# A change to a kernel

A Trainium2 kernel in raw Bass. Each change is traced through the code before it is run; then its result is given, and at the end why.

## The inputs

The reference program's inputs, by name, type and shape:

~~~text
x: float32 [32, 256, 256]
ctx_1024: float32 [32, 77, 256]
mask_1xSxS2_ff0: float32 [1, 256, 77]
g_xattn: float32 [2]
g_ffn: float32 [2]
L0_xattn_kernel_q: float32 [1, 1, 256, 256]
L0_xattn_kernel_k: float32 [1, 1, 256, 256]
L0_xattn_kernel_v: float32 [1, 1, 256, 256]
L0_xattn_bias_q: float32 [256]
L0_xattn_bias_k: float32 [256]
L0_xattn_bias_v: float32 [256]
L0_ffn_k0: bool [512, 1024]
L0_ffn_k1: bool [1024, 1024]
L0_ffn_k2: bool [1024, 256]
L0_ffn_s0: float32 []
L0_ffn_s1: float32 []
L0_ffn_s2: float32 []
L1_xattn_Wq: float32 [256, 256]
L1_xattn_Wkv: float32 [32, 256]
L1_xattn_Wc: float32 [256, 256]
L1_ffn_gate_w: float32 [256, 64]
L1_ffn_shared_gate_w: float32 [256, 1]
L1_ffn_shared_gate_up_w: float32 [256, 1024]
L1_ffn_shared_down_w: float32 [512, 256]
L1_ffn_expert_gate_up_w: float32 [64, 256, 256]
L1_ffn_expert_down_w: float32 [64, 128, 256]
~~~

## The kernel

This version passes the check below. Parts that the changes do not touch are left out, as marked.

~~~python
from contextlib import ExitStack
import numpy as np
import concourse.bass as bass
from concourse import mybir
F32 = mybir.dt.float32
F16 = mybir.dt.float16
BF16 = mybir.dt.bfloat16
I32 = mybir.dt.int32
U32 = mybir.dt.uint32
U8 = mybir.dt.uint8
ALU = mybir.AluOpType
ACT = mybir.ActivationFunctionType
AX = mybir.AxisListType.X
P = 128
NB, S, D = 32, 256, 256
S2 = 77
T2, C2 = S // P, D // P
F = 1024
FK = F // P
H, DH = 16, 16
HC = P // DH
HB = HC // 2
PH = 2
HP = HC // PH
Q4 = P // 4
VW = DH + 1
E, IE, IS, CAP, TOPK = 64, 128, 512, 128, 8
SK = IS // P
NT = NB * S
XR = D + E
TW = XR + 1
EPS = 1e-5
WS = 64.0
HS = 1.0 / 32
# ... lines 35 to 41 stand in the diff
    return slice(mine[0], mine[-1] + 1), PARTS[mine[0]][1], PARTS[mine[-1]][1]
def w(eng, sem, value):
    if isinstance(value, int) and value <= 0:
        return
    eng.wait_ge(sem, value)
class Many:
    def __init__(self, sem, per):
        self.sem, self.per = sem, per
    def nth(self, j, b):
        return b * self.per + j + 1
class Steps:
    def __init__(self, eng, sem, per):
        self.eng, self.sem, self.per = eng, sem, per
# ... lines 55 to 64 left out
def build(nc, x, ctxT, maskT, g_xattn, g_ffn, wq0, wk0, wv0, bq0, bk0, bv0, k0, k1, k2, s0, s1, s2,
          wqT1, wkvT1, wcT1, gates_w, sgu_w, sdown_w, e_wts, out, table):
    es = ExitStack()
    with es:
        def sb(name, shape, dt=F32):
            return es.enter_context(nc.sbuf_tensor(name, shape, dt))
        def sem(name):
            return es.enter_context(nc.semaphore(name))
        def sems(name, n):
            return [sem(f"{name}{i}") for i in range(n)]
        def many(name, per):
            return Many(sem(name), per)
        bank = [es.enter_context(nc.psum_tensor(f"bank{i}", [P, 512], F32)) for i in range(2)]
        ps_lg = es.enter_context(nc.psum_tensor("ps_lg", [P, 2, 512], F32))
        ps_pt0 = es.enter_context(nc.psum_tensor("ps_pt0", [P, 512], F32))
        ps_m = es.enter_context(nc.psum_tensor("ps_m", [P, 512], F32))
        ps_tr = es.enter_context(nc.psum_tensor("ps_tr", [P, 512], F32))
        ps_yo = es.enter_context(nc.psum_tensor("ps_yo", [P, 512], F32))
# ... lines 83 to 86 left out
        def turned(k):
            return ps_pt[k % 2][:, 0:len(TURNED[k % 2]) * P].rearrange("p (c n) -> p c n", n=P)
        def two(ap):
            return ap[:, :].rearrange("p (a n) -> p a n", a=2)
        ident = sb("ident", [P, P])
# ... lines 92 to 160 left out
        cx_h, cx_l = sb("cx_h", [P, C2, S2], F16), sb("cx_l", [P, C2, S2], F16)
        kr_h, kr_m, kr_x = (sb(name, [P, S2], F16) for name in ("kr_h", "kr_m", "kr_x"))
        lowpart = sb("lowpart", [P, 1], F16)
        kst = sb("kst", [P, PH, S2], F16)
        qst = sb("qst", [P, C2, HP, S], F16)
        vpc = sb("vpc", [S2, DH])
        qp_h, qp_l = sb("qp_h", [P, C2, S], F16), sb("qp_l", [P, C2, S], F16)
# ... lines 168 to 170 left out
        hot = sb("hot", [P, T2, S2], F16)
        cnt = sb("cnt", [S2, 1])
        vc = sb("vc", [S2, DH])
# ... lines 174 to 180 stand in the diff
        at_h, at_l = sb("at_h", [P, C2, S], F16), sb("at_l", [P, C2, S], F16)
# ... lines 182 to 189 stand in the diff
        ltm = sb("ltm", [P, T2])
        ex = sb("ex", [P, T2, E])
        e8 = sb("e8", [P, T2, 8])
# ... lines 193 to 195 left out
        chosen = sb("chosen", [P, T2, E], F16)
# ... lines 197 to 220 left out
        consts2 = sem("consts2")
# ... lines 222 to 236 left out
        q_rdy, q_ev, s_rdy, s_ev, l_ok = sem("q_rdy"), sem("q_ev"), sem("s_rdy"), sem("s_ev"), sem("l_ok")
        sv_rdy, sv_ev, x1_ok = sem("sv_rdy"), sem("sv_ev"), sem("x1_ok")
        l0_rdy, l0_hi, l0_lo = (many(n, FK // 2) for n in ("l0_rdy", "l0_hi", "l0_lo"))
# ... lines 240 to 251 stand in the diff
        av_dve = sem("av_dve")
        wc_rdy, x3_ok = sem("wc_rdy"), sem("x3_ok")
        rt_rdy, rt_max, rt_exp, rt_dve, ch_ok = (sem(n) for n in ("rt_rdy", "rt_max", "rt_exp", "rt_dve", "ch_ok"))
        cp_rdy, pos_ev, slots_ok, scattered, xr_out = (sem(n) for n in ("cp_rdy", "pos_ev", "slots_ok", "scattered", "xr_out"))
        gu_rdy, gu_th, gu_ac, gu_dve = many("gu_rdy", 4), many("gu_th", 4), many("gu_ac", 4), sem("gu_dve")
        ac_hi, ac_lo = many("ac_hi", 4), many("ac_lo", 4)
# ... lines 258 to 273 left out
        def on(b):
            return not isinstance(b, int) or 0 <= b < NB
# ... lines 276 to 304 left out
        block = es.enter_context(nc.Block())
        @block.sync
        def _(sp):
# ... lines 308 to 320 left out
            def pass_rows(b):
                sp.wait_ge(ch_ok, b + 1)
                sp.wait_ge(ln_nm[3], 2 * b + 2)
                if written(b)[0] is xs:
                    w(sp, scattered, 16 * T2 * TOPK * b)
                sp.dma_start(written(b)[0][:, :, 0:XR], xr[:, :, :]).then_inc(xr_out, 16)
            def store_x4(b):
                sp.wait_ge(x4_ok, b + 1)
                sp.dma_start(out[bass.ds(b * S, S)].rearrange("(t p) n -> p t n", p=P), x4[:, :, :]).then_inc(x4_out, 16)
# ... lines 330 to 335 left out
            for dst, src in small:
                sp.dma_start(dst, src.partition_broadcast(P)).then_inc(small_dma, 16)
            sp.dma_start(bqk[:, 0, :], bq0).then_inc(small_dma, 16)
            sp.dma_start(bqk[:, 1, :], bk0).then_inc(small_dma, 16)
            sp.dma_start(mT[:, :], maskT).then_inc(small_dma, 16)
            for k in range(3):
# ... lines 342 to 348 stand in the diff
                sp.dma_start(table[es.start * CAP:es.stop * CAP].rearrange("(e c) n -> c e n", c=CAP),
                             xg[1][:, :].unsqueeze(1).to_broadcast([P, len(es), TW])).then_inc(table_dma, 16)
            sp.wait_ge(bools_ok, 1)
# ... lines 352 to 354 left out
            sp.wait_ge(bools_ok, 2)
# ... lines 356 to 411 left out
        def _(pool):
# ... lines 413 to 427 left out
            g.affine_select(out=headmask[:, :], in_=headmask[:, :], compare_op=ALU.is_gt, fill=0.0,
                            base=DH, pattern=[[DH, HC]], channel_multiplier=-1).then_inc(consts2, 1)
            pool.wait_ge(consts2, 9)
            g.tensor_tensor(halfmask[:, :], headmask[:, 0:HB], headmask[:, HB:HC], ALU.add).then_inc(consts2, 1)
            pool.wait_ge(consts2, 10)
            g.tensor_tensor(pairmask[:, :], halfmask[:, 0:PH], halfmask[:, PH:HB], ALU.add).then_inc(consts2, 1)
            g.iota(iota_k[:, :], pattern=[[1, S2]], base=0, channel_multiplier=0,
                   allow_small_or_imprecise_dtypes=True).then_inc(consts2, 1)
            g.iota(ebase[:, :], pattern=[[-CAP, E]], base=NT, channel_multiplier=0,
                   allow_small_or_imprecise_dtypes=True).then_inc(consts2, 1)
            g.iota(tokf[:, :], pattern=[[P, T2]], base=-S, channel_multiplier=1,
                   allow_small_or_imprecise_dtypes=True).then_inc(consts2, 1)
            g.iota(spare[:, :], pattern=[[CAP, 2]], base=NT + CAP, channel_multiplier=1,
                   allow_small_or_imprecise_dtypes=True).then_inc(consts2, 1)
            g.memset(ones16[:, :], 1.0).then_inc(consts2, 1)
            g.memset(pad_in[:, :], 0.0).then_inc(consts2, 1)
            g.memset(minushalf[:, :], -0.5).then_inc(consts2, 1)
            g.memset(carry[:, :], 0.0).then_inc(consts2, 1)
            g.memset(ctx_h[:, :, :], 0.0).then_inc(consts2, 1)
            g.memset(ctx_l[:, :, :], 0.0).then_inc(consts2, 1)
            for rows in xg:
# ... lines 449 to 461 stand in the diff
                pool.wait_ge(ctx_in, 16 * b + 16)
                w(pool, v_rdy, b)
                w(pool, cx_ok, 2 * b)
# ... lines 465 to 467 left out
                g.tensor_tensor(ctx_l[:, :, 0:S2], ctx[:, :, :], ctx_h[:, :, 0:S2], ALU.subtract).then_inc(ctx_split, 1)
            def take_ctx(b):
# ... lines 470 to 472 left out
                g.tensor_copy(cx_h[:, :, :], ctx_h[:, :, 0:S2]).then_inc(cx_ok, 1)
                g.tensor_copy(cx_l[:, :, :], ctx_l[:, :, 0:S2]).then_inc(cx_ok, 1)
# ... lines 475 to 481 stand in the diff
                g.tensor_copy(kr_h[:, :], kr32[:, :]).then_inc(kr_hi, 1)
                pool.wait_ge(kr_hi, 2 * b + 2)
                g.tensor_tensor(kr_m[:, :], kr_h[:, :], lowpart[:, 0:1].to_broadcast([P, S2]), ALU.mult).then_inc(kb_ok, 1)
                pool.wait_ge(kb_ok, 3 * b + 1)
                g.tensor_tensor(kr_x[:, :], kr32[:, :], kr_m[:, :], ALU.subtract).then_inc(handoff, 1)
                pool.wait_ge(handoff, b + 1)
                n = 3 * Q4
                g.tensor_tensor(kst[0:n, :, :], kr_x[0:n, :].unsqueeze(1).to_broadcast([n, PH, S2]),
                                pairmask[0:n, :].unsqueeze(2).to_broadcast([n, PH, S2]), ALU.mult).then_inc(kb_ok, 2)
            GROUPS = {"a": range(0, 2), "b": range(2, 3), "c": range(3, 4), "d": range(4, 6), "e": range(6, 7), "f": range(7, 8),
                      "g": range(8, 9), "h": range(9, 10), "i": range(10, 12), "j": range(12, 14), "k": range(14, T2 * TOPK)}
            def scatter(b, group):
# ... lines 494 to 497 left out
                paced = {"b": (tr_rdy[4], b + 2), "f": (gu_rdy.sem, gu_rdy.nth(2, b + 1)), "g": (l0_rdy.sem, l0_rdy.nth(0, b + 3)),
                         "h": (l0_rdy.sem, l0_rdy.nth(1, b + 3)), "j": (lg_rdy.sem, lg_rdy.nth(0, b + 2)),
                         "k": (pt_rdy.sem, pt_rdy.nth(0, b + 2))}
# ... lines 501 to 524 left out
            def ln_norm(b):
# ... lines 526 to 529 left out
                for t in range(T2):
                    last = g.tensor_scalar(xn[0][:, t, :], x0[:, t, :], rs[0][:, t:t + 1], nb[0][:, t:t + 1], ALU.mult, ALU.add)
# ... lines 532 to 584 left out
            def add_out(e, u):
# ... lines 586 to 589 left out
                g.indirect_dma_start(
                    out=out, out_offset=bass.IndirectOffsetOnAxis(ap=aid[u][:, 0:1], axis=0),
                    in_=ey[u][:, :], in_offset=None, bounds_check=NT + 3 * CAP - 1, oob_is_err=False,
                    compute_op=ALU.add).then_inc(e_out[u % 2], 16)
# ... lines 594 to 596 left out
        @block.scalar
        def _(act):
            a = nc.scalar
            def split_high(ks):
                for k in ks:
                    src, landed, hi, lo = splits[k]
                    act.wait_ge(split_in[k], 16)
                    if hi is None:
                        for h in range(HC):
                            last = a.activation(wkr_h[:, :, h * DH:(h + 1) * DH], landed, ACT.Copy, scale=WS)
                        last.then_inc(setup_hi, 1)
# ... lines 608 to 614 stand in the diff
                    w(act, xr_out, 16 * b)
                for t in range(T2):
                    a.activation(dst[:, t, 0:D], src[:, t, :], ACT.Identity, bias=nb[i][:, t:t + 1],
                                 scale=rs[i][:, t:t + 1]).then_inc(ln_nm[i], 1)
            def tr_high(i, b, dst):
                act.wait_ge(tr_rdy[i], b + 1)
                a.activation(dst[:, :, :], two(ps_turned[i]), ACT.Copy).then_inc(tr_hi[i], 1)
            def a_kv(b):
# ... lines 623 to 627 left out
                a.activation(kr32[:, :], ps_lg[:, 0, 2 * P:2 * P + S2], ACT.Copy, scale=1 / (WS * float(np.sqrt(DH)))).then_inc(kp_ev, 1)
            def a_vals(b):
                act.wait_ge(v_ev, b + 1)
                a.activation(vp32[:, :], ps_pt0[0:S2, D:VN], ACT.Copy, scale=1 / WS).then_inc(vp_ev, 1)
# ... lines 632 to 638 left out
            def a_s(b):
                act.wait_ge(s_rdy, b + 1)
                w(act, l_ok, b)
                a.activation(s32[:, :], ps_lg[0:S2, 0, 0:S], ACT.Relu, scale=1 / 16.0).then_inc(s_ev, 1)
            def a_sv(b):
                act.wait_ge(sv_rdy, b + 1)
                w(act, x1_ok, b)
                a.activation(o32[:, :, :], ps_lg[:, 1, :].rearrange("p (t n) -> p t n", t=T2), ACT.Relu).then_inc(sv_ev, 1)
            def b_l0(j, b):
# ... lines 648 to 650 left out
                a.activation(h0_h[:, 2 * j:2 * j + 2, :], two(bank[j % 2]), ACT.Relu).then_inc(l0_hi.sem, 1)
            def b_l1(j, b):
                act.wait_ge(l1_rdy.sem, l1_rdy.nth(j, b))
                w(act, l2_rdy, b)
                a.activation(h1_h[:, 2 * j:2 * j + 2, :], two(bank[j % 2]), ACT.Relu).then_inc(l1_hi.sem, 1)
# ... lines 656 to 669 stand in the diff
                blocks = TURNED[k % 2]
                a.activation(pt_h[:, blocks.start:blocks.stop, :], turned(k), ACT.Copy).then_inc(pt_hi_ok.sem, 1)
            def c_vb(b):
                act.wait_ge(vb_rdy, b + 1)
                a.activation(vb[:, :, :, :].rearrange("p s a n -> p (s a n)"), ps_tr[:, 0:len(PARTS) * 2 * VW], ACT.Copy).then_inc(vb_ok, 1)
            def d_route(b):
                act.wait_ge(rt_max, b + 1)
                w(act, ch_ok, b)
                w(act, x4_ok, b)
                for t in range(T2):
                    a.activation(ex[:, t, :], ps_pt0[:, t * (E + 1):t * (E + 1) + E], ACT.Exp, bias=ltm[:, t:t + 1], scale=1 / WS)
                a.activation(sgt[:, :], ps_pt0[:, 0:T2 * (E + 1)].rearrange("p (t n) -> p t n", t=T2)[:, :, E],
# ... lines 682 to 689 stand in the diff
                a.activation(ac_h[:, j, :], ac[:, j, :], ACT.Copy).then_inc(ac_hi.sem, 1)
            def first(n):
# ... lines 692 to 702 left out
                if on(n):
                    b_l0(1, n)
# ... lines 705 to 732 stand in the diff
                m, c = n + 1, n - 1
                if on(m):
                    a_q(m)
                    a_kv(m)
                if on(n):
                    b_l1(2, n)
# ... lines 739 to 828 left out
        def _(pe):
            mm = nc.tensor.matmul
# ... lines 831 to 858 left out
            def a_kv(b):
                pe.wait_ge(ctx_split, b + 1)
                for m in range(C2):
                    three(ps_lg[:, 0, m * P:m * P + S2],
                          [(wk_h[:, c, m * P:(m + 1) * P], wk_l[:, c, m * P:(m + 1) * P], ctx_h[:, c, 0:S2], ctx_l[:, c, 0:S2]) for c in range(C2)])
                three(ps_lg[:, 0, 2 * P:2 * P + S2],
                      [(wkr_h[:, c, :], wkr_l[:, c, :], ctx_h[:, c, 0:S2], ctx_l[:, c, 0:S2]) for c in range(C2)]).then_inc(kv_rdy, 1)
            def a_vals(b):
                w(pe, pt_lo_ok.sem, pt_lo_ok.nth(6, b - 2))
                three(ps_pt0[:, 0:VN],
                      [(ctx_h[:, c, :], ctx_l[:, c, :], wv_h[:, c, :], wv_l[:, c, :]) for c in range(C2)]).then_inc(v_rdy, 1)
            def feature_major(dst, wh, wl, xh, xl):
                for m in range(C2):
                    ins = three(dst[:, m, :],
# ... lines 873 to 879 stand in the diff
                pe.wait_ge(kp_ev, b + 1)
                pe.wait_ge(q_ev, b + 1)
                for c in range(C2):
                    ins = mm(ps_lg[0:S2, 0, 0:S], kp32[:, c, :], q32[:, c, :], start=(c == 0), stop=(c == C2 - 1))
                ins.then_inc(s_rdy, 1)
            def a_sv(b):
                pe.wait_ge(l_ok, b + 1)
                pe.wait_ge(vr_ev, b + 1)
                for t in range(T2):
                    ins = mm(ps_lg[:, 1, t * D:(t + 1) * D], l32[:, t * P:(t + 1) * P], v32r[:, :], start=True, stop=True)
                ins.then_inc(sv_rdy, 1)
            def b_l0(j, b):
                if j == 0:
# ... lines 893 to 895 left out
                    w(pe, gu_ac.sem, gu_ac.nth(2, b - 2))
                elif j == 1:
                    w(pe, gu_ac.sem, gu_ac.nth(3, b - 2))
# ... lines 899 to 904 left out
            def b_l1(m, b):
                j = m // 2
                if m == 0 and isinstance(b, int) and b == 0:
                    pe.wait_ge(bools_ok, 2)
                if m % 2 == 0:
                    if j < 2:
                        pe.wait_ge(l0_lo.sem, l0_lo.nth(j + 2, b))
                        pe.wait_ge(l0_lo.sem, l0_lo.nth(3, b))
                    else:
                        pe.wait_ge(l1_lo.sem, l1_lo.nth(j - 2, b))
                for i, hp in enumerate((h0_h, h0_l)):
                    for k in range(FK):
                        ins = mm(two(bank[j % 2])[:, m % 2, :], wb1[:, k, m * P:(m + 1) * P], hp[:, k, :],
                                 start=(i == 0 and k == 0), stop=(i == 1 and k == FK - 1))
                if m % 2:
                    ins.then_inc(l1_rdy.sem, 1)
# ... lines 921 to 938 left out
            def c_am(b):
                pe.wait_ge(qp_lo, b + 1)
                pe.wait_ge(cx_ok, 2 * b + 2)
                for t in range(T2):
                    tt = slice(t * P, (t + 1) * P)
                    ins = three(ps_tr[:, t * S2:(t + 1) * S2],
                                [(qp_h[:, c, tt], qp_l[:, c, tt], cx_h[:, c, :], cx_l[:, c, :]) for c in range(C2)])
                ins.then_inc(am_rdy, 1)
            def c_cnt(b):
                pe.wait_ge(hot_ok, b + 1)
                for t in range(T2):
                    mm(ps_tr[:, 2 * P:2 * P + S2], ones16[:, :], hot[:, t, :], start=(t == 0), stop=(t == T2 - 1))
# ... lines 951 to 973 stand in the diff
                    w(pe, rt_exp, b)
# ... lines 975 to 981 stand in the diff
                for i, (k, h, at) in enumerate(PARTS):
                    ins = mm(ps_tr[:, i * 2 * VW:(i + 1) * 2 * VW], wide[:, P - at:2 * P - at], vc2[:, :, :].rearrange("p a n -> p (a n)"),
                             start=True, stop=True)
                ins.then_inc(vb_rdy, 1)
            def c_av(r, b):
                pe.wait_ge(pt_lo_ok.sem, pt_lo_ok.nth(2 * r, b))
                pe.wait_ge(pt_lo_ok.sem, pt_lo_ok.nth(2 * r + 1, b))
                if r == 0:
                    pe.wait_ge(vb_ok, b + 1)
                else:
                    pe.wait_ge(av_ev.sem, av_ev.nth(r - 1, b))
                for k in range(PC):
                    mine, h0, h1 = parts_of(k)
                    for half, pt in enumerate((pt_h, pt_h, pt_l)):
                        ins = mm(ps_m[:, h0 * VW:(h1 + 1) * VW], pt[:, k, :], vb[:, mine, half % 2, :],
                                 start=(k == 0 and half == 0), stop=(k == PC - 1 and half == 2), skip_group_check=True)
                ins.then_inc(av_rdy.sem, 1)
            def c_att(b):
                w(pe, pos_ev, b)
                pe.wait_ge(av_ev.sem, av_ev.nth(3, b))
                for t in range(T2):
                    for c in range(C2):
                        ins = nc.tensor.transpose(two(ps_tr)[:, c, t * P:(t + 1) * P], att[:, t, c * P:(c + 1) * P], ident[:, :])
                ins.then_inc(tr_rdy[4], 1)
            def token_major(dst, xh, xl, wh, wl, kk):
                for t in range(T2):
                    tt = slice(t * P, (t + 1) * P)
                    ins = three(dst[:, t, :], [(xh[:, c, tt], xl[:, c, tt], wh[:, c, :], wl[:, c, :]) for c in range(kk)])
# ... lines 1010 to 1013 left out
            def d_route(b):
                pe.wait_ge(tr_lo[3], b + 1)
                if isinstance(b, int):
                    pe.wait_ge(pt_lo_ok.sem, pt_lo_ok.nth(6, b))
# ... lines 1018 to 1048 left out
            def d_dn(t, b):
                w(pe, x2_ok, b + 2 if not isinstance(b, int) else min(b + 2, NB))
                tt = slice(t * P, (t + 1) * P)
# ... lines 1052 to 1058 left out
            def first(n):
# ... lines 1060 to 1075 left out
                if on(d):
                    d_dn(1, d)
                if on(n):
# ... lines 1079 to 1116 stand in the diff
                m, c = n + 1, n - 1
                if on(m):
                    a_q(m)
# ... lines 1120 to 1156 left out
            def last_batch(b):
# ... lines 1158 to 1163 left out
                d_gu(1, b)
                d_cp(b)
                d_gu(2, b)
# ... lines 1167 to 1173 stand in the diff
            pe.wait_ge(setup_lo, 10)
            body(1)
            body(2)
# ... lines 1177 to 1184 left out
            pe.wait_ge(gu_ac.sem, gu_ac.nth(3, NB - 1))
# ... lines 1186 to 1230 left out
        def _(dve):
# ... lines 1232 to 1237 left out
            def split_low(ks):
                for k in ks:
                    src, landed, hi, lo = splits[k]
                    dve.wait_ge(setup_hi, k + 1)
                    if hi is None:
                        for h in range(HC):
                            hs = slice(h * DH, (h + 1) * DH)
                            last = v.scalar_tensor_tensor(wkr_l[:, :, hs], landed, WS, wkr_h[:, :, hs], ALU.mult, ALU.subtract)
# ... lines 1246 to 1287 left out
            def ln_sums(i, b, src, made, each=1):
# ... lines 1289 to 1291 left out
                for t in range(T2):
                    last = v.bn_stats(stats[i][:, t, :], src[:, t, :])
                ln_chain[i].did(last)
            def ln_moments(i):
# ... lines 1296 to 1298 left out
                for t in range(T2):
                    last = v.bn_aggr(mv[i][:, t, :], stats[i][:, t, :])
# ... lines 1301 to 1322 left out
            def a_x1(b):
# ... lines 1324 to 1326 left out
                v.scalar_tensor_tensor(x1[:, :, :], o32[:, :, :], G0X, x0[:, :, :], ALU.mult, ALU.add).then_inc(x1_ok, 1)
            def b_lo(hi, lo, hh, hl, j, b):
                dve.wait_ge(hi.sem, hi.nth(j, b))
                v.scalar_tensor_tensor(hl[:, 2 * j:2 * j + 2, :], two(bank[j % 2]), 0.0, hh[:, 2 * j:2 * j + 2, :],
                                       ALU.max, ALU.subtract).then_inc(lo.sem, 1)
            def b_l0(j, b):
                b_lo(l0_hi, l0_lo, h0_h, h0_l, j, b)
            def b_l1(j, b):
                b_lo(l1_hi, l1_lo, h1_h, h1_l, j, b)
            def b_x2(b):
# ... lines 1337 to 1339 left out
                w(dve, ln_nm[2], 2 * b)
                v.scalar_tensor_tensor(x2[:, :, :], two(ps_yo), F0, x1_kept[:, :, :], ALU.mult, ALU.add).then_inc(x2_ok, 1)
# ... lines 1342 to 1354 stand in the diff
                cch.start(b)
                plain(1)
                for t in range(T2):
                    last = v.max(am8[:, t, :], ps_tr[:, t * S2:(t + 1) * S2])
                cch.did(last)
                cch.wait()
                plain(2)
                for t in range(T2):
                    last = v.max_index(ami[:, t, :], am8[:, t, :], ps_tr[:, t * S2:(t + 1) * S2])
                cch.did(last)
# ... lines 1365 to 1367 left out
                for t in range(T2):
                    last = v.tensor_scalar(hot[:, t, :], iota_k[:, :], amf[:, t:t + 1], None, ALU.is_equal)
                last.then_inc(hot_ok, 1)
            def c_counts(b):
                dve.wait_ge(cnt_rdy, b + 1)
# ... lines 1373 to 1378 stand in the diff
                v.tensor_copy(vc2[:, 0, DH:VW], cnt[:, :])
                dve.wait_ge(handoff, b + 1)
                cch.did(v.tensor_scalar(vc[:, :], vpc[:, :], cnt[:, 0:1], None, ALU.mult))
                cch.wait()
                v.tensor_copy(vc2[:, 0, 0:DH], vc[:, :]).then_inc(av_dve, 1)
# ... lines 1384 to 1403 stand in the diff
                dve.wait_ge(av_dve, 5 * b + r + 2)
                v.tensor_tensor(att[:, t, c * P:(c + 1) * P].rearrange("p (h n) -> p h n", n=DH), av[:, :, 0:DH],
                                rden[:, :].unsqueeze(2).to_broadcast([P, HC, DH]), ALU.mult).then_inc(av_ev.sem, 1)
            def c_x3(b):
                dve.wait_ge(wc_rdy, b + 1)
                w(dve, x4_ok, b)
                v.scalar_tensor_tensor(x3[:, :, :], two(ps_m), G1X, x2[:, :, :], ALU.mult, ALU.add).then_inc(x3_ok, 1)
            def d_max(b):
                dve.wait_ge(rt_rdy, b + 1)
                plain(3)
                for t in range(T2):
                    last = v.max(lt8[:, t, :], ps_pt0[:, t * (E + 1):t * (E + 1) + E])
                last.then_inc(lt_ok, 1)
                dve.wait_ge(lt_ok, b + 1)
                v.tensor_scalar(ltm[:, :], lt8[:, :, 0], -1 / WS, None, ALU.mult).then_inc(rt_max, 1)
            def d_choose(b):
# ... lines 1420 to 1422 left out
                for t in range(T2):
                    last = v.max(e8[:, t, :], ex[:, t, :])
# ... lines 1425 to 1427 left out
                for t in range(T2):
                    last = v.match_replace(erp[:, t, :], e8[:, t, :], ex[:, t, :], -1.0)
# ... lines 1430 to 1436 left out
                for t in range(T2):
                    last = v.scalar_tensor_tensor(xr[:, t, D:XR], ex[:, t, :], er8[:, t:t + 1], chosen[:, t, :], ALU.mult, ALU.mult)
                last.then_inc(ch_ok, 1)
            def d_pos(b):
# ... lines 1441 to 1444 left out
                v.tensor_tensor(carry[:, :], ps_tr[:, T2 * E:(T2 + 1) * E], carry[:, :], ALU.add).then_inc(pos_ev, 1)
            def d_slots(b):
# ... lines 1447 to 1452 left out
                rch.did(v.tensor_tensor(val[:, :, :], key[:, :, :], kept[:, :, :], ALU.mult))
                rch.wait()
                plain(6)
                for t in range(T2):
                    last = v.max(v8[:, t, :], val[:, t, :])
                rch.did(last)
                rch.did(v.tensor_scalar(tokf[:, :], tokf[:, :], float(S), None, ALU.add))
                rch.wait()
                v.tensor_copy(rows[:, :, XR], tokf[:, :]).then_inc(tok_ok, 1)
                v.tensor_scalar(slots[:, :, :], v8[:, :, :], -1.0, float(NT), ALU.mult, ALU.add).then_inc(slots_ok, 1)
                rch.end()
# ... lines 1464 to 1472 stand in the diff
            def d_x4(b):
                dve.wait_ge(dn_rdy, b + 1)
                dve.wait_ge(rt_exp, b + 1)
                w(dve, x4_out, 16 * b)
                v.tensor_scalar(sgc[:, :], sgt[:, :], 1.0, G1F, ALU.add, ALU.mult).then_inc(sg_ok, 1)
                dve.wait_ge(sg_ok, b + 1)
                for t in range(T2):
                    last = v.scalar_tensor_tensor(x4[:, t, :], two(ps_yo)[:, t, :], sgc[:, t:t + 1], x3[:, t, :], ALU.mult, ALU.add)
                last.then_inc(x4_ok, 1)
            def first(n):
# ... lines 1483 to 1501 left out
                    b_l0(2, n)
                if on(n):
# ... lines 1504 to 1542 stand in the diff
            def second(n):
                m, c = n + 1, n - 1
                if on(c):
                    c_norm(3, c)
                if on(n):
                    b_l1(1, n)
                if on(m):
                    a_v(m)
                if on(n):
                    b_l1(2, n)
# ... lines 1553 to 1607 left out
                d_ac(3, b)
                d_x4(b)
# ... lines 1610 to 1616 stand in the diff
            a_v(0)
            a_l(0)
# ... lines 1619 to 1707 left out
~~~

## The check

Each version is built for the chip and then run in the instruction-level simulator with its race detector on. The run must end, and the outputs must be finite and agree with the reference within bounds. A version can fail by a data race, a semaphore race, a deadlock, NaN or inf, wrong values, a read of memory that it has not written, or a refusal by the build. The simulator fills memory that was never written with NaN and refuses most reads of bytes that still belong to an earlier tile. The race detector takes semaphore waits and drains, with what follows from them, as order. Queue order serves between TensorE's matmuls and transposes, except in the row-tile case below; on another engine it does not order a compute instruction's write after an earlier compute instruction's read, whatever the distance. It also counts as data races, when nothing orders them, two engines on one PSUM bank and 32-partition quadrant, reads included; two matmuls from different row tiles of one tiling mode into one bank and quadrant; and two Pool instructions in which different Q7 cores both read or both write the same 16 partitions, the cores being counted from each operand's start partition. A wait on an engine's compute instruction covers its earlier compute instructions. Most reads of SBUF or PSUM bytes last written under another tensor's name are refused, padding included.

## Change 1, to the kernel above

~~~diff
--- before.py
+++ after.py
@@ -35,7 +35,7 @@
 FAR = 61440.0
 XD = 4
 PC = -(-HC * S2 // P)
-TURNED = [range(0, 3), range(3, PC)]
+TURNED = [range(0, 2), range(2, PC)]
 PARTS = [(k, h, h * S2 - k * P) for k in range(PC) for h in range(HC) if -S2 < h * S2 - k * P < P]
 def parts_of(k):
     mine = [i for i, part in enumerate(PARTS) if part[0] == k]
@@ -174,7 +174,7 @@
         vc2 = sb("vc2", [S2, 2, VW], F16)
         vb = sb("vb", [P, len(PARTS), 2, VW], F16)
         rmax = [sb(f"rmax{i}", [P, HC]) for i in range(2)]
-        p32 = sb("p32", [P, PC * P])
+        p32 = [sb(f"p32_{i}", [P, PC * P]) for i in range(2)]
         pt_h, pt_l = sb("pt_h", [P, PC, P], F16), sb("pt_l", [P, PC, P], F16)
         rden = sb("rden", [P, HC])
         att = sb("att", [P, T2, D])
@@ -182,8 +182,8 @@
         x3 = sb("x3", [P, T2, D])
         xr = sb("xr", [P, T2, XR])
         xs = sb("xs", [P, T2, TW])
-        th = sb("th", [P, IS // P, S])
-        ga = sb("ga", [P, 4, S])
+        th = sb("th", [P, 2, S])
+        ga = sb("ga", [P, 2, S])
         ac = sb("ac", [P, SK, S])
         ac_h, ac_l = sb("ac_h", [P, SK, S], F16), sb("ac_l", [P, SK, S], F16)
         lt8 = sb("lt8", [P, T2, 8])
@@ -240,12 +240,12 @@
         l1_rdy, l1_hi, l1_lo = (many(n, FK // 2) for n in ("l1_rdy", "l1_hi", "l1_lo"))
         l2_rdy, x2_ok = sem("l2_rdy"), sem("x2_ok")
         lt_ok, sg_ok = sem("lt_ok"), sem("sg_ok")
-        cx_ok, kr_hi, qst_ok = sem("cx_ok"), sem("kr_hi"), sem("qst_ok")
+        cx_ok, kr_hi, qst_ok, qst_a = sem("cx_ok"), sem("kr_hi"), sem("qst_ok"), sem("qst_a")
         handoff, kb_ok, ctx_hi = sem("handoff"), sem("kb_ok"), sem("ctx_hi")
         qp_rdy, qp_hi, qp_lo = sem("qp_rdy"), sem("qp_hi"), sem("qp_lo")
         am_rdy, hot_ok, c_dve = sem("am_rdy"), sem("hot_ok"), sem("c_dve")
         cnt_rdy, mrow_ok, vc_ok = sem("cnt_rdy"), sem("mrow_ok"), sem("vc_ok")
-        lg_rdy, z_ok, p_ok = (many(n, 4) for n in ("lg_rdy", "z_ok", "p_ok"))
+        lg_rdy, z_ok, p_ok = (many(n, 8) for n in ("lg_rdy", "z_ok", "p_ok"))
         pt_rdy, pt_hi_ok, pt_lo_ok = (many(n, 8) for n in ("pt_rdy", "pt_hi_ok", "pt_lo_ok"))
         vb_rdy, vb_ok = sem("vb_rdy"), sem("vb_ok")
         av_rdy, av_ev = many("av_rdy", 4), many("av_ev", 4)
@@ -342,7 +342,7 @@
                 load_bools(k)
             for k in FOR_C:
                 load_split(k)
-            sp.wait_ge(consts2, 31)
+            sp.wait_ge(consts2, 32)
             for k in range(3):
                 sp.dma_start(out[NT + k * CAP:NT + (k + 1) * CAP], xg[0][:, 0:D]).then_inc(table_dma, 16)
             def clear_table(es):
@@ -449,13 +449,14 @@
                 g.memset(rows[:, 0:XR], 0.0).then_inc(consts2, 1)
             g.memset(xg[1][:, XR:TW], float(NT)).then_inc(consts2, 1)
             g.memset(vc2[:, :, :], 0.0).then_inc(consts2, 1)
-            g.memset(p32[:, HC * S2:PC * P], 0.0).then_inc(consts2, 1)
+            for probs in p32:
+                g.memset(probs[:, HC * S2:PC * P], 0.0).then_inc(consts2, 1)
             g.memset(lowpart[:, :], 1.0).then_inc(consts2, 1)
-            pool.wait_ge(consts2, 29)
+            pool.wait_ge(consts2, 30)
             g.affine_select(out=lowpart[:, :], in_=lowpart[:, :], compare_op=ALU.is_ge, fill=0.0,
                             base=-2 * Q4, pattern=[[0, 1]], channel_multiplier=1).then_inc(consts2, 1)
             g.memset(pool_pad[:, :], 0.0).then_inc(consts2, 1)
-            pool.wait_ge(consts2, 31)
+            pool.wait_ge(consts2, 32)
             def plain(site):
                 return g.tensor_tensor(pool_pad[:, site:site + 1], pad_in[:, :], pad_in[:, :], ALU.mult)
             def split_ctx(b):
@@ -475,7 +476,7 @@
             def take_keys(b):
                 pool.wait_ge(kp_ev, b + 1)
                 pool.wait_ge(vp_ev, b + 1)
-                w(pool, lg_rdy.sem, lg_rdy.nth(3, b - 1))
+                w(pool, lg_rdy.sem, lg_rdy.nth(7, b - 1))
                 w(pool, vc_ok, b)
                 plain(1)
                 g.tensor_copy(vpc[:, :], vp32[:, :]).then_inc(kr_hi, 1)
@@ -608,7 +609,7 @@
                     else:
                         a.activation(hi, landed, ACT.Copy, scale=WS).then_inc(setup_hi, 1)
             split_high(FOR_A)
-            act.wait_ge(consts2, 31)
+            act.wait_ge(consts2, 32)
             def ln_norm(i, b, src, dst):
                 act.wait_ge(ln_cf[i], b + 1)
                 if i == 3:
@@ -656,14 +657,21 @@
             def c_qp(b):
                 act.wait_ge(qp_rdy, b + 1)
                 a.activation(qp_h[:, :, :], two(ps_m), ACT.Copy, scale=1 / WS).then_inc(qp_hi, 1)
-            def c_exp(r, b):
-                act.wait_ge(z_ok.sem, z_ok.nth(r, b))
-                if r:
-                    act.wait_ge(pt_rdy.sem, pt_rdy.nth(2 * r - 1, b))
+            def c_stack(b):
+                act.wait_ge(qp_hi, b + 1)
+                w(act, lg_rdy.sem, lg_rdy.nth(7, b - 1))
+                for p in range(HP):
+                    last = a.activation(qst[2 * Q4:3 * Q4, :, p, :], qp_h[p * Q4:(p + 1) * Q4, :, :], ACT.Copy)
+                last.then_inc(qst_a, 1)
+            def c_exp(i, b):
+                r, g_ = divmod(i, 2)
+                act.wait_ge(z_ok.sem, z_ok.nth(i, b))
+                if r > 1:
+                    act.wait_ge(pt_rdy.sem, pt_rdy.nth(2 * r - 3, b))
                 else:
-                    w(act, pt_rdy.sem, pt_rdy.nth(7, b - 1))
-                for h in range(HC):
-                    ins = a.activation(p32[:, h * S2:(h + 1) * S2], ps_lg[:, h // HB, h % HB * S2:(h % HB + 1) * S2], ACT.Exp, bias=rmax[r % 2][:, h:h + 1])
+                    w(act, pt_rdy.sem, pt_rdy.nth(2 * r + 5, b - 1))
+                for h in range(g_ * HB, (g_ + 1) * HB):
+                    ins = a.activation(p32[r % 2][:, h * S2:(h + 1) * S2], ps_lg[:, g_, h % HB * S2:(h % HB + 1) * S2], ACT.Exp, bias=rmax[r % 2][:, h:h + 1])
                 ins.then_inc(p_ok.sem, 1)
             def c_pt(k, b):
                 act.wait_ge(pt_rdy.sem, pt_rdy.nth(k, b))
@@ -682,8 +690,11 @@
                              ACT.Tanh, scale=0.5 / WS).then_inc(rt_exp, 1)
             def d_gu(j, b):
                 act.wait_ge(gu_rdy.sem, gu_rdy.nth(j, b))
-                w(act, gu_ac.sem, gu_ac.nth(j, b - 1))
-                a.activation(th[:, j, :], bank[j % 2][:, 0:S], ACT.Tanh, scale=0.5 / WS).then_inc(gu_th.sem, 1)
+                if j < 2:
+                    w(act, gu_ac.sem, gu_ac.nth(j + 2, b - 1))
+                else:
+                    act.wait_ge(gu_ac.sem, gu_ac.nth(j - 2, b))
+                a.activation(th[:, j % 2, :], bank[j % 2][:, 0:S], ACT.Tanh, scale=0.5 / WS).then_inc(gu_th.sem, 1)
             def d_ac(j, b):
                 act.wait_ge(gu_ac.sem, gu_ac.nth(j, b))
                 w(act, dn_rdy, b)
@@ -705,28 +716,35 @@
                     b_l0(2, n)
                 if on(d):
                     d_route(d)
+                if on(c):
+                    c_stack(c)
                 if on(n):
                     b_l0(3, n)
                 if on(c):
                     c_exp(0, c)
+                    c_exp(1, c)
                     c_vb(c)
+                if on(n):
+                    b_l1(0, n)
+                if on(c):
                     c_pt(0, c)
+                    c_exp(2, c)
                     c_pt(1, c)
-                    c_exp(1, c)
+                    c_exp(3, c)
                 if on(m):
                     tr_high(0, m, xt_h[0])
-                if on(n):
-                    b_l1(0, n)
                 if on(c):
                     c_pt(2, c)
+                    c_exp(4, c)
                     c_pt(3, c)
-                    c_exp(2, c)
+                    c_exp(5, c)
+                if on(n):
+                    b_l1(1, n)
+                if on(c):
                     c_pt(4, c)
+                    c_exp(6, c)
                     c_pt(5, c)
-                if on(n):
-                    b_l1(1, n)
-                if on(c):
-                    c_exp(3, c)
+                    c_exp(7, c)
                     c_pt(6, c)
                     c_pt(7, c)
             def second(n):
@@ -873,7 +891,7 @@
                                 [(wh[:, c, m * P:(m + 1) * P], wl[:, c, m * P:(m + 1) * P], xh[:, c, :], xl[:, c, :]) for c in range(C2)])
                 return ins
             def a_q(b):
-                w(pe, p_ok.sem, p_ok.nth(3, b - 2))
+                w(pe, p_ok.sem, p_ok.nth(7, b - 2))
                 pe.wait_ge(tr_lo[0], b + 1)
                 feature_major(ps_lg[:, 1, :].rearrange("p (a n) -> p a n", a=2), wq_h, wq_l, xt_h[0], xt_l[0]).then_inc(q_rdy, 1)
             def a_s(b):
@@ -951,23 +969,24 @@
                 for t in range(T2):
                     ins = mm(ps_tr[0:S2, 3 * P:3 * P + 1], hot[:, t, :], ones16[:, 0:1], start=(t == 0), stop=(t == T2 - 1))
                 ins.then_inc(cnt_rdy, 1)
-            def c_lg(r, b):
-                t, c = divmod(r, C2)
-                if r == 0:
+            def c_lg(i, b):
+                r, g_ = divmod(i, 2)
+                c, t = divmod(r, T2)
+                if i == 0:
                     pe.wait_ge(sv_ev, b + 2 if not isinstance(b, int) else min(b + 2, NB))
                     pe.wait_ge(kb_ok, 3 * b + 3)
                     pe.wait_ge(mrow_ok, b + 1)
-                    pe.wait_ge(qst_ok, b + 1)
-                else:
-                    pe.wait_ge(p_ok.sem, p_ok.nth(r - 1, b))
+                    pe.wait_ge(qst_a, b + 1)
+                elif r:
+                    pe.wait_ge(p_ok.sem, p_ok.nth(i - 2, b))
+                if t == 0 and g_ == 0:
+                    pe.wait_ge(qst_ok, 2 * b + c + 1)
                 tt = slice(t * P, (t + 1) * P)
-                for p in range(HP):
-                    g_, at = divmod(p, HP // 2)
-                    ins = mm(ps_lg[:, g_, at * PH * S2:(at + 1) * PH * S2], qst[:, c, p, tt], kst[:, :, :], start=True, stop=True)
+                for at in range(HP // 2):
+                    ins = mm(ps_lg[:, g_, at * PH * S2:(at + 1) * PH * S2], qst[:, c, g_ * (HP // 2) + at, tt], kst[:, :, :], start=True, stop=True)
                 ins.then_inc(lg_rdy.sem, 1)
             def c_pt(k, b):
-                if k % 2 == 0:
-                    pe.wait_ge(p_ok.sem, p_ok.nth(k // 2, b))
+                pe.wait_ge(p_ok.sem, p_ok.nth(k, b))
                 if k >= 2:
                     pe.wait_ge(pt_lo_ok.sem, pt_lo_ok.nth(k - 2, b))
                 elif k == 0:
@@ -975,7 +994,7 @@
                 else:
                     w(pe, x4_ok, b)
                 for j, block in enumerate(TURNED[k % 2]):
-                    ins = nc.tensor.transpose(turned(k)[:, j, :], p32[:, block * P:(block + 1) * P], ident[:, :])
+                    ins = nc.tensor.transpose(turned(k)[:, j, :], p32[k // 2 % 2][:, block * P:(block + 1) * P], ident[:, :])
                 ins.then_inc(pt_rdy.sem, 1)
             def c_vb(b):
                 pe.wait_ge(vc_ok, b + 1)
@@ -1079,38 +1098,44 @@
                     b_l1(0, n)
                 if on(c):
                     c_lg(0, c)
+                    c_lg(1, c)
                     c_vb(c)
                 if on(n):
                     b_l1(1, n)
                 if on(c):
+                    c_lg(2, c)
                     c_pt(0, c)
-                    c_lg(1, c)
+                if on(n):
+                    b_l1(2, n)
+                if on(c):
+                    c_lg(3, c)
                     c_pt(1, c)
-                if on(n):
-                    b_l1(2, n)
                 if on(m):
                     transposes(0, m, xn[0])
                 if on(c):
+                    c_lg(4, c)
+                    c_pt(2, c)
+                if on(n):
+                    b_l1(3, n)
+                if on(c):
+                    c_lg(5, c)
+                    c_pt(3, c)
                     c_av(0, c)
-                    c_lg(2, c)
-                    c_pt(2, c)
-                    c_pt(3, c)
-                if on(n):
-                    b_l1(3, n)
+                if on(n):
+                    b_l1(4, n)
+                if on(c):
+                    c_lg(6, c)
+                    c_pt(4, c)
                 if on(d):
                     d_cp(d)
                 if on(c):
                     c_av(1, c)
-                    c_lg(3, c)
-                    c_pt(4, c)
+                if on(n):
+                    b_l1(5, n)
+                if on(c):
+                    c_lg(7, c)
                     c_pt(5, c)
-                if on(n):
-                    b_l1(4, n)
-                if on(c):
                     c_av(2, c)
-                if on(n):
-                    b_l1(5, n)
-                if on(c):
                     c_pt(6, c)
                     c_pt(7, c)
             def second(n):
@@ -1167,7 +1192,7 @@
                 d_gu(3, b)
                 d_dn(0, b)
                 d_dn(1, b)
-            pe.wait_ge(consts2, 31)
+            pe.wait_ge(consts2, 32)
             pe.wait_ge(setup_lo, 5)
             body(-1)
             body(0)
@@ -1342,13 +1367,13 @@
             def c_qp(b):
                 dve.wait_ge(qp_hi, b + 1)
                 v.scalar_tensor_tensor(qp_l[:, :, :], two(ps_m), 1 / WS, qp_h[:, :, :], ALU.mult, ALU.subtract).then_inc(qp_lo, 1)
-            def c_stack(b):
+            def c_stack(c, b):
                 dve.wait_ge(qp_lo, b + 1)
+                w(dve, lg_rdy.sem, lg_rdy.nth(7, b - 1))
                 for p in range(HP):
                     mine = slice(p * Q4, (p + 1) * Q4)
-                    v.tensor_copy(qst[Q4:2 * Q4, :, p, :], qp_l[mine, :, :])
-                    v.tensor_copy(qst[0:Q4, :, p, :], qp_h[mine, :, :])
-                    last = v.tensor_copy(qst[2 * Q4:3 * Q4, :, p, :], qp_h[mine, :, :])
+                    v.tensor_copy(qst[Q4:2 * Q4, c, p, :], qp_l[mine, c, :])
+                    last = v.tensor_copy(qst[0:Q4, c, p, :], qp_h[mine, c, :])
                 last.then_inc(qst_ok, 1)
             def c_argmax(b):
                 dve.wait_ge(am_rdy, b + 1)
@@ -1373,6 +1398,7 @@
                 far = slice(3 * Q4, P)
                 v.tensor_scalar(kst[far, :, :], ps_tr[far, 2 * P:2 * P + S2].unsqueeze(1).to_broadcast([Q4, PH, S2]),
                                 0.0, -FAR, ALU.is_equal, ALU.mult).then_inc(mrow_ok, 1)
+            def c_values(b):
                 cch.did(v.tensor_copy(cnt[:, :], ps_tr[0:S2, 3 * P:3 * P + 1]))
                 cch.wait()
                 w(dve, vb_rdy, b)
@@ -1384,20 +1410,21 @@
                 dve.wait_ge(av_dve, 5 * b + 1)
                 v.tensor_tensor(vc2[:, 1, 0:DH], vc[:, :], vc2[:, 0, 0:DH], ALU.subtract).then_inc(vc_ok, 1)
                 cch.end()
-            def c_max(r, b):
-                dve.wait_ge(lg_rdy.sem, lg_rdy.nth(r, b))
-                lg = ps_lg[:, :, 0:HB * S2].rearrange("p g (h k) -> p g h k", k=S2)
+            def c_max(i, b):
+                r, g_ = divmod(i, 2)
+                dve.wait_ge(lg_rdy.sem, lg_rdy.nth(i, b))
                 if r > 1:
-                    dve.wait_ge(p_ok.sem, p_ok.nth(r - 2, b))
+                    dve.wait_ge(p_ok.sem, p_ok.nth(i - 4, b))
                 else:
-                    w(dve, p_ok.sem, p_ok.nth(r + 2, b - 1))
-                v.tensor_reduce(rmax[r % 2][:, :].rearrange("p (g h) -> p g h", g=2), lg, AX, ALU.max, negate=True).then_inc(z_ok.sem, 1)
+                    w(dve, p_ok.sem, p_ok.nth(i + 4, b - 1))
+                v.tensor_reduce(rmax[r % 2][:, g_ * HB:(g_ + 1) * HB], ps_lg[:, g_, 0:HB * S2].rearrange("p (h k) -> p h k", k=S2),
+                                AX, ALU.max, negate=True).then_inc(z_ok.sem, 1)
             def c_pt(k, b):
                 dve.wait_ge(pt_hi_ok.sem, pt_hi_ok.nth(k, b))
                 cc = slice(TURNED[k % 2].start, TURNED[k % 2].stop)
                 v.tensor_tensor(pt_l[:, cc, :], turned(k), pt_h[:, cc, :], ALU.subtract).then_inc(pt_lo_ok.sem, 1)
             def c_norm(r, b):
-                t, c = divmod(r, C2)
+                c, t = divmod(r, T2)
                 dve.wait_ge(av_rdy.sem, av_rdy.nth(r, b))
                 av = ps_m[:, 0:HC * VW].rearrange("p (h n) -> p h n", n=VW)
                 v.reciprocal(rden[:, :], av[:, :, DH]).then_inc(av_dve, 1)
@@ -1464,9 +1491,9 @@
             def d_gu(j, b):
                 dve.wait_ge(gu_th.sem, gu_th.nth(j, b))
                 two_ = two(bank[j % 2])
-                v.scalar_tensor_tensor(ga[:, j, :], th[:, j, :], 1.0, two_[:, 0, :], ALU.add, ALU.mult).then_inc(gu_dve, 1)
+                v.scalar_tensor_tensor(ga[:, j % 2, :], th[:, j % 2, :], 1.0, two_[:, 0, :], ALU.add, ALU.mult).then_inc(gu_dve, 1)
                 dve.wait_ge(gu_dve, 4 * b + j + 1)
-                v.scalar_tensor_tensor(ac[:, j, :], ga[:, j, :], 0.5 / (WS * WS), two_[:, 1, :], ALU.mult, ALU.mult).then_inc(gu_ac.sem, 1)
+                v.scalar_tensor_tensor(ac[:, j, :], ga[:, j % 2, :], 0.5 / (WS * WS), two_[:, 1, :], ALU.mult, ALU.mult).then_inc(gu_ac.sem, 1)
             def d_ac(j, b):
                 dve.wait_ge(ac_hi.sem, ac_hi.nth(j, b))
                 v.tensor_tensor(ac_l[:, j, :], ac[:, j, :], ac_h[:, j, :], ALU.subtract).then_inc(ac_lo.sem, 1)
@@ -1504,39 +1531,44 @@
                     b_l0(3, n)
                 if on(c):
                     c_counts(c)
-                    c_stack(c)
+                    c_stack(0, c)
+                    c_max(0, c)
+                    c_max(1, c)
+                    c_values(c)
+                    c_max(2, c)
                 if on(d):
                     d_x4(d)
-                if on(c):
-                    c_max(0, c)
                 if on(m) and on(n):
                     ln_first(m)
                 if on(c):
-                    c_max(1, c)
                     c_pt(0, c)
+                    c_max(3, c)
+                    c_stack(1, c)
                     c_pt(1, c)
+                    c_max(4, c)
                 if on(d):
                     d_choose(d)
+                if on(n):
+                    b_l1(0, n)
                 if on(m):
                     tr_low(0, m, xt_l[0], xt_h[0])
                 if on(c):
-                    c_max(2, c)
+                    c_pt(2, c)
+                    c_max(5, c)
                     c_norm(0, c)
-                    c_pt(2, c)
                     c_pt(3, c)
-                if on(n):
-                    b_l1(0, n)
+                    c_max(6, c)
                 if on(d):
                     d_pos(d)
                 if on(d) and not on(n):
                     d_slots(d)
                 if on(c):
-                    c_max(3, c)
+                    c_pt(4, c)
                     c_norm(1, c)
-                    c_pt(4, c)
+                    c_max(7, c)
                     c_pt(5, c)
+                    c_pt(6, c)
                     c_norm(2, c)
-                    c_pt(6, c)
                     c_pt(7, c)
                 if on(d) and on(n):
                     d_slots(d)
@@ -1610,7 +1642,7 @@
             v.memset(qst[3 * Q4:P, :, :, :], FAR)
             ln_first(0)
             split_low(FOR_A)
-            dve.wait_ge(consts2, 31)
+            dve.wait_ge(consts2, 32)
             tr_low(0, 0, xt_l[0], xt_h[0])
             fold_gates()
             from_bools(0)
~~~

### Trace

1. Hunks in order.
- TURNED: `range(0, 2), range(2, PC)`, which moves one block from the first PSUM turn buffer to the second.
- `p32` becomes two buffers. `th` and `ga` shrink to two slots.
- New semaphore `qst_a`. `lg_rdy, z_ok, p_ok` go from 4 to 8 per batch. `consts2` totals go from 31 to 32.
- `take_keys` waits `lg_rdy.nth(7, ...)`.
- ScalarE: new `c_stack`, `c_exp` by half-bank, `d_gu` on two slots, new order in `first`.
- PE: `a_q`, `c_lg` in halves, `c_pt` source and wait, new order in `first`.
- VectorE: `c_stack(c, b)`, `c_values` split off, `c_max` in halves, `c_norm` index swap, `d_gu` slots, new order in `first`.

2. Shapes. HC = 8 and S2 = 77 give 616 columns, so PC = ceil(616/128) = 5. The second turn is 3 × 128 = 384 fp32, inside a 512-column bank. Each `c_lg` half fills HB*S2 = 308 columns of one bank. The two matmuls per half write columns 0:154 and 154:308, each with `start=True` and no later accumulation. Nothing is lost there.

3. `consts2`. The one memset of `p32` becomes two, one more increment. The `lowpart` wait moves from 29 to 30 and the total from 31 to 32, in Pool, sync, act, PE and dve alike. The counts agree.

4. Do the two `p32` slots survive reuse? Slot r%2 is read by `c_pt(2r)` and `c_pt(2r+1)`. `c_exp` at r = 2 (i = 4, 5) waits `pt_rdy.nth(1, b)`, the last reader of r = 0. At r = 3 it waits nth(3). At r = 0 it waits nth(5, b-1), the last reader of r = 2; at r = 1, nth(7, b-1). PE transposes complete in program order, so each wait covers both readers.
   The other side: `c_pt(k)` waits `p_ok.nth(k, b)`. For k = 0 that covers heads 0 to 3, columns 0:308, and blocks 0 and 1 need columns 0:256. For k = 1, blocks 2 to 4 need both halves, and nth(1) covers both. This is why TURNED moved.

5. `rmax`. `c_max(4)` overwrites half 0 of slot 0 and waits `p_ok.nth(0, b)`. `c_max(0)` at the next batch waits nth(4, b-1), the last reader of that half. Covered.

6. `ps_lg` banks. `c_lg(2)` overwrites bank 0 after `p_ok.nth(0, b)`. `c_exp(0)` itself waited `z_ok.nth(0)`, so the `c_max` read is also before. `c_lg(1)` has no wait of its own, but PE has passed the i = 0 waits on `sv_ev`, and the earlier VectorE and ScalarE work on these banks is reached through those. `c_max(1)` on bank 1 and `c_exp(0)` on bank 0 are different banks.

7. `qst`. VectorE fills quarters 0 and 1 for feature half c, while ScalarE fills quarter 2 for both halves. Both wait `lg_rdy.nth(7, b-1)`. `c_lg(0)` waits `qst_a` b+1 and `qst_ok` 2b+1; `c_lg(4)` (r = 2, c = 1, t = 0) waits `qst_ok` 2b+2. `c_stack(1, c)` is issued after `c_max(3, c)` and before `c_max(4, c)`, so PE receives it. With r = 2c + t, `c_norm` uses the same `divmod(r, T2)`.

8. `th` and `ga`. `ga[0]` is rewritten at j = 2 after `gu_th(2)`. ScalarE produced that only after `gu_ac.nth(0, b)`, the completion of the read of `ga[0]` and of the earlier read of `th[0]`. At j = 0 the wait is `gu_ac.nth(2, b-1)`. This closes too.

9. The new PE order in `first`, for batch c: lg0, lg1, vb, lg2, pt0, lg3, pt1, lg4, **pt2**, lg5, **pt3**, **av0**, lg6, **pt4**, av1, lg7, pt5, av2, pt6, pt7. The old order was lg0, pt0, lg1, pt1, av0, lg2, pt2, pt3, av1, lg3, pt4, pt5, av2, pt6, pt7. So av0 used to precede pt2, and now follows pt2 and pt3; av1 now follows pt4. Who depended on that?

10. `pt_h, pt_l` remain single: `sb("pt_h", [P, PC, P], F16)`. `c_av(0)` reads `pt[:, k, :]` for k = 0..4 from both. The ScalarE writer is fully printed:
   `act.wait_ge(pt_rdy.sem, pt_rdy.nth(k, b))`, `blocks = TURNED[k % 2]`, then `a.activation(pt_h[:, blocks.start:blocks.stop, :], turned(k), ...)`.
   It has no wait on `av_rdy`. Under the old order, `pt_rdy.nth(2, b)` came from a transpose issued after av0's matmuls, and a wait on a PE instruction covers its earlier ones, so av0's reads were done. Under the new order pt2 precedes av0, so `pt_rdy.nth(2, b)` = 8b+3 says nothing about it.

11. Could another wait on ScalarE's queue order it? Before `c_pt(2, c)` ScalarE runs c_exp 0 to 3, c_vb, b_l1(0), c_pt 0 and 1, tr_high(0). Their waits are `z_ok` up to nth(3), `pt_rdy` up to nth(1) of this batch, the vb, l1, l2 and `tr_rdy[0]` signals. On PE, `transposes(0, m, ...)` and b_l1(0), b_l1(1) are all issued before av0. None requires `av_rdy.nth(0, c)`. `z_ok` comes from `c_max(3)`, which on VectorE precedes `c_norm(0)`. So no chain leads from av0's completion to the `pt_h[:, 0:2]` write.
   The reverse direction: does av0 wait for that write? It waits `pt_lo_ok` nth(0) and nth(1), `vb_ok`, and PE's earlier waits are at most `p_ok.nth(3)`. `c_exp(3)` is issued before ScalarE's c_pt(2), so that does not cover it either. The read by av0 and the write by ScalarE are unordered both ways.

12. The same holds for `pt_l`: VectorE's `c_pt(2, c)` waits only `pt_hi_ok.nth(2)` and is issued before `c_norm(0, c)`, where `av_rdy.nth(0)` is first awaited. Likewise pt4 against av1: ScalarE's c_pt(4) waits `pt_rdy.nth(4)`, issued before av1, while av1 still reads blocks 0 and 1 of r = 1. For k = 3 and ScalarE, `pt_rdy.nth(3)` also precedes av0. The pair pt6 against av2 keeps its old order and is safe.

13. Does a deadlock come first? VectorE `c_norm(0)` sits after `c_pt(2)` and `c_max(5)`. PE reaches av0 with `p_ok` 3 and `pt_lo_ok` 1, both earlier. `c_max(5)` needs lg5, before av0. PE lg6 needs `p_ok.nth(4)`; `c_exp(4)` needs `z_ok.nth(4)` and `pt_rdy.nth(1)`. b_l1(4) on PE needs `l1_lo.nth(0)`, from VectorE's b_l1(0) before its c_pt(2). av2 needs `av_ev.nth(1)`, from `c_norm(1)` before `c_max(7)`. No cycle appears, so execution reaches the overlap.

14. Weighing. The build has no evident objection: the ScalarE copies start at partitions 0, 32, 64 and 96. Values could also go wrong, since block data of r = 1 may replace r = 0 before av0 reads it, but the missing order exists on every schedule and the race detector sees it. The forecast is a data race on `pt_h` (and `pt_l`) between ScalarE/VectorE `c_pt(2)` and PE `c_av(0)`, in the first batch that runs the c stage.

Verdict before the run: it fails with a data race (chance of passing: 3 in 100).

### Result

The version failed with a data race.

~~~text
RaceCondition: Single-core race (core 0)
READ(pt_h) without proper synchronization with prior op WRITE(pt_h) which is Activation instruction #86, but this READ is only synchronized with Activation instructions through #84.
Prior Instruction I-1430 : ACT Activation wait:S[pt_rdy]>=3 out=[dt.float16@pt_h_set:[[640, 128], [1, 256]]] in=[dt.float32@ps_pt0_set:[[512, 128], [1, 256]], 0, 1, 0] func=ActivationFunctionType.Copy  update:S[pt_hi_ok]++1
Current Instruction I-2903 :  PE Matmult wait:S[vb_ok]>=1 out=[dt.float32@ps_m_set:[[512, 128], [1, 34]]] in=[dt.float16@vb_set:[[408, 128], [34, 2], [1, 17]], dt.float16@pt_h_set:[[640, 128], [1, 128]]] start_tensor_calc=True stop_tensor_calc=False tile_size=(128, 128) tile_position=(0, 0) 
~~~

## Trying a fix

Step 10 found it. I-1430, Activation #86 waiting `pt_rdy` >= 3, is ScalarE's `c_pt(2)`; I-2903 is PE's `c_av(0)` reading `pt_h` block 0, ordered only through #84. Both averages return before the next turn, which also mends step 12's `pt_l` and `c_av(1)` cases.

~~~diff
--- before.py
+++ after.py
@@ -1115,4 +1115,5 @@
                 if on(c):
                     c_lg(4, c)
+                    c_av(0, c)
                     c_pt(2, c)
                 if on(n):
@@ -1121,14 +1122,13 @@
                     c_lg(5, c)
                     c_pt(3, c)
-                    c_av(0, c)
                 if on(n):
                     b_l1(4, n)
                 if on(c):
                     c_lg(6, c)
-                    c_pt(4, c)
                 if on(d):
                     d_cp(d)
                 if on(c):
                     c_av(1, c)
+                    c_pt(4, c)
                 if on(n):
                     b_l1(5, n)
~~~

`pt_rdy` of turns 2 and 4 now covers the reads of `c_av(0)` and `c_av(1)`, so both `pt_h` and `pt_l` writers follow them. Counts and space stay. `c_av(0)` needs VectorE's `c_pt(1)`, and `c_av(1)` needs `c_norm(0)` and `c_pt(3)`, all queued before work needing the moved turns, so no cycle appears. `d_cp` again precedes `c_av(1)` and turn 4, as in the passing kernel. A second race in left-out lines remains possible. Chance of passing: 84 in 100.

The patched version passed the check.

The run confirms that the order put back suffices in the simulator; the patched version was not run on a chip. The patch cures the fault. It gives up a small part of the change: in PE's queue, turns 2 and 3 stand behind `c_av(0)` again and turn 4 behind `c_av(1)`. The half-bank logits and the two `p32` buffers stay. The swap of `c_av(1)` and turn 4 was not tested alone.

## Why change 1 failed

The rule comes from the check: queue order does not reach across engines, and of an engine's instructions a wait on one covers only those that the engine issued up to it. Before the change PE issued `c_av(0, c)` ahead of `c_pt(2, c)`, so the wait on that turn also proved the reads finished. The order would be missing on a chip too: the Trainium skill's architecture page says that engines run in parallel and synchronize only through semaphores. Wrong probabilities on a chip: not run.

The trace in hindsight. The cause was reached before the run. Steps 9 to 11 decided it and hold: the new PE order, the single `pt_h`, and `pt_rdy.nth(2, b)` = 8b+3. Recounted: 616 columns, five blocks, the `consts2` total of 32, the `p_ok` and `pt_rdy` indices, and both PE orders. Step 9's list of the old order leaves out `c_vb`, which stood between lg0 and pt0; nothing rests on that. Step 6 rested partly on left-out lines for the earlier users of `ps_lg`. The hazards of step 12, `pt_l` and `c_pt(4)` against `c_av(1)`, follow from the code though the message does not name them; the patched version has neither. Its pass also settles, for the patched version in the simulator, the doubts on `p32`, `rmax`, `qst`, `th`, `ga` and deadlock.

To carry over. When a producer is moved ahead of the previous round's consumer on one engine's queue, check every tensor between them whose slot the new round reuses, because another engine's wait on that producer may have been the only proof that the consumer had finished reading.
